# A change to a kernel

A Trainium2 kernel in Tile for eight cores. Each change is traced through the code before it is run; then its result is given, and at the end why.

## The inputs

From the reference program:

~~~python
kernel_name = 'mk_xattn_ffn_d1_seqx_r8_7f13d6'
~~~

The reference program's inputs, by name, type and shape, before any split over the cores:

~~~text
x: bfloat16 [8, 256, 256]
ctx_512: bfloat16 [8, 1601, 64]
L0_xattn_Wq: bfloat16 [2048, 256]
L0_xattn_w_kc_q: bfloat16 [16, 128, 192]
L0_xattn_w_kc_kv: bfloat16 [16, 128, 64]
L0_xattn_W_qr: bfloat16 [16, 192, 64]
L0_xattn_W_kr: bfloat16 [16, 64, 64]
L0_xattn_Wo: bfloat16 [256, 2048]
L0_ffn_in_gamma: bfloat16 [256]
L0_ffn_in_beta: bfloat16 [256]
L0_ffn_agg_w: bfloat16 [256, 256]
L0_ffn_agg_b: bfloat16 [256]
L0_ffn_pn_gamma: bfloat16 [256]
L0_ffn_pn_beta: bfloat16 [256]
L0_ffn_d1_w: bfloat16 [256, 1024]
L0_ffn_d1_b: bfloat16 [1024]
L0_ffn_d2_w: bfloat16 [1024, 256]
L0_ffn_d2_b: bfloat16 [256]
L0_ffn_bc_w: bfloat16 [256, 256]
L0_ffn_bc_b: bfloat16 [256]
L0_ffn_gate_w: bfloat16 [256, 256]
L0_ffn_gate_b: bfloat16 [256]
L0_ffn_out_gamma: bfloat16 [256]
L0_ffn_out_beta: bfloat16 [256]
~~~

## The kernel

This version passes the check below.

~~~python
import contextlib
import numpy as np
import ml_dtypes
from concourse import mybir, bass
from concourse.replica_groups import get_cc_xor_peer_info
F32 = mybir.dt.float32
BF = mybir.dt.bfloat16
I32 = mybir.dt.int32
AF = mybir.ActivationFunctionType
ALU = mybir.AluOpType
AX = mybir.AxisListType
W8 = ("core_a", "core_b", "hbm")
NCH = 13
SUM_LO, SUM_HI = 1e-30, 1e30
EPS_A = float(ml_dtypes.bfloat16(2e-6))
EPS_B = float(ml_dtypes.bfloat16(256e-6 - 127 * EPS_A))
ERF_A = [0.00022905065861350646, 0.0034082910107109506, 0.050955695062380861, 0.18520832239976145, 1.128379143519084]
ERF_B = [-1.1791602954361697e-7, 2.3547966471313185e-5, 0.0010179625278914885, 0.014070470171167667, 0.11098505178285362, 0.49746925110067538, 1.0]
def input_shard_spec():
    return {
        "x": (W8, None, None),
        "ctx_512": (W8, None, None),
        "L0_xattn_Wq": (W8, None),
        "L0_xattn_w_kc_q": (W8, None, None),
        "L0_xattn_w_kc_kv": (W8, None, None),
        "L0_xattn_W_qr": (W8, None, None),
        "L0_xattn_W_kr": (W8, None, None),
        "L0_xattn_Wo": (None, W8),
    }
def _tables():
    inv = 1.0 / 10000.0 ** (np.arange(0, 64, 2, dtype=np.float32) / np.float32(64))
    t = np.arange(1601, dtype=np.float32)
    fr = t[:, None] * inv[None, :]
    sin = np.repeat(np.sin(fr), 2, axis=-1)
    cos = np.repeat(np.cos(fr), 2, axis=-1)
    sgn = np.concatenate([-np.ones(32), np.ones(32)]).astype(np.float32)
    sin = sin * sgn[None]
    ct = np.zeros((128, NCH, 64), np.float32)
    st = np.zeros((128, NCH, 64), np.float32)
    mk = np.zeros((128, NCH), np.float32)
    for p in range(123):
        ct[p] = cos[p * 13:(p + 1) * 13]
        st[p] = sin[p * 13:(p + 1) * 13]
        mk[p] = 1
    ct[123, 11:13] = cos[1599:1601]
    st[123, 11:13] = sin[1599:1601]
    mk[123, 11:13] = 1
    a = np.concatenate([ct[:, :4].reshape(128, -1), st[:, :4].reshape(128, -1), mk], axis=1)
    b = np.concatenate([ct[:, 4:].reshape(128, -1), st[:, 4:].reshape(128, -1)], axis=1)
    return a.astype(ml_dtypes.bfloat16), b.astype(ml_dtypes.bfloat16)
def _pad_mask():
    m = np.zeros((1, NCH, 128), np.float32)
    m[0, :, 123:] = -1e30
    m[0, 11:13, 123] = 0
    o = np.zeros((128, 7, 128), np.float32)
    o[0] = m[0, 0::2]
    o[64, :6] = m[0, 1::2]
    return o.reshape(128, 896).astype(ml_dtypes.bfloat16)
def kernel(tc, ins, outs):
    nc = tc.nc
    V, A, T, G, S = nc.vector, nc.scalar, nc.tensor, nc.gpsimd, nc.sync
    g = lambda n: ins["L0_xattn_" + n]
    f = lambda n: ins["L0_ffn_" + n]
    x, ctx, out = ins["x"], ins["ctx_512"], outs[0]
    ta, tb_ = _tables()
    tabA_d = nc.inline_tensor(ta, name="ropeA")
    tabB_d = nc.inline_tensor(tb_, name="ropeB")
    idn = np.zeros((128, 130), np.float32)
    idn[:, :128] = np.eye(128)
    idn[127, 128] = 1
    neg_d = nc.inline_tensor(_pad_mask(), name="padmask")
    id_d = nc.inline_tensor(idn.astype(ml_dtypes.bfloat16), name="ident")
    ET = mybir.EngineType
    RG = [list(range(8))]
    with contextlib.ExitStack() as es:
        cst = es.enter_context(tc.sbuf_pool(name="cst", bufs=1))
        wk = es.enter_context(tc.sbuf_pool(name="wk", bufs=2))
        pp = es.enter_context(tc.sbuf_pool(name="pp", bufs=3))
        psS = es.enter_context(tc.psum_pool(name="psS", bufs=2))
        psA = es.enter_context(tc.psum_pool(name="psA", bufs=1))
        psM = es.enter_context(tc.psum_pool(name="psM", bufs=1))
        psZ = es.enter_context(tc.psum_pool(name="psZ", bufs=1))
        es.enter_context(tc.manual_schedule(engines={ET.PE, ET.DVE, ET.Activation, ET.Pool, ET.SP}))
        def c(name, shape, dt=BF):
            return cst.tile(shape, dt, name=name, tag=name)
        def w(name, shape, dt=F32):
            return wk.tile(shape, dt, name=name, tag=name)
        def pm(name, shape, dt=F32):
            return psM.tile(shape, dt, name=name, tag="m")
        def pz(name, shape, dt=F32):
            return psZ.tile(shape, dt, name=name, tag="z")
        def pS(name, shape, dt=F32):
            return psS.tile(shape, dt, name=name, tag="S")
        aall = c("aall", [128, 8, 256])
        nall = c("nall", [128, 8, 256])
        gall = c("gall", [128, 8, 256])
        evs = [c("every%d" % st, [128, 8, 256]) for st in range(2)]
        evk = c("everyk", [1, 8, 2])
        evf = c("everyf", [128, 8, 512])
        cc = es.enter_context(tc.collective(replica_groups=RG, shared_outs=[aall[:], nall[:], gall[:], evs[0][:], evs[1][:], evf[:], evk[:]], sems=7))
        s0, s1, s2 = cc.sems[0], cc.sems[1], cc.sems[4]
        ident = c("ident_sb", [128, 130])
        wq = c("wq", [128, 2, 256])
        wkq = c("wkq", [128, 2, 192])
        wqr = c("wqr", [96, 2, 2, 64])
        wkr = c("wkr", [64, 2, 64])
        wkv = c("wkv", [128, 2, 64])
        wo = c("wo", [128, 2, 256])
        xs = c("xs", [128, 2, 256])
        kv = c("kv", [128, NCH, 64])
        tabA = c("tabA", [128, 512 + NCH])
        tabB = c("tabB", [128, 9 * 128])
        warm = c("warm", [128, 512])
        nhalf = c("nhalf", [128, 1], F32)
        onesc = c("onesc", [128, 1])
        V.memset(warm[:], 0.0)
        V.memset(kv[96:128], 0.0)
        V.memset(nhalf[:], -0.5)
        G.memset(onesc[:], 1.0)
        S.dma_start(out=xs[:], in_=x[0, :, :].rearrange("(t p) d -> p t d", p=128))
        S.dma_start(out=wq[:], in_=g("Wq")[:, :].rearrange("(h k) d -> k h d", h=2))
        S.dma_start(out=wkq[:], in_=g("w_kc_q")[:, :, :].rearrange("h k q -> k h q"))
        S.dma_start(out=ident[:], in_=id_d[:, :])
        for a in range(2):
            S.dma_start(out=wqr[:, a], in_=g("W_qr")[:, 96 * a:96 * a + 96, :].rearrange("h q r -> q h r"))
        S.dma_start(out=wkr[:], in_=g("W_kr")[:, :, :].rearrange("h d r -> d h r"))
        ctxv = ctx[0, 0:1599, :].rearrange("(p c) d -> p c d", c=NCH)
        S.dma_start(out=kv[0:123, 0:4], in_=ctxv[:, 0:4, :])
        S.dma_start(out=tabA[:], in_=tabA_d[:, :])
        S.dma_start(out=kv[0:123, 4:13], in_=ctxv[:, 4:13, :])
        S.dma_start(out=kv[123:124, 11:13, :], in_=ctx[0:1, 1599:1601, :])
        S.dma_start(out=tabB[:], in_=tabB_d[:, :])
        S.dma_start(out=wkv[:], in_=g("w_kc_kv")[:, :, :].rearrange("h k d -> k h d"))
        S.dma_start(out=wo[:], in_=g("Wo")[:, :].rearrange("(t p) k -> p t k", p=128))
        gw = c("gw", [128, 2, 256])
        S.dma_start(out=gw[:], in_=f("gate_w")[:, :].rearrange("(c p) n -> p c n", p=128))
        prm = c("prm", [20, 128])
        r0 = 0
        for nm, n in (("in_gamma", 2), ("in_beta", 2), ("agg_b", 2), ("pn_gamma", 2), ("pn_beta", 2), ("d2_b", 2), ("d1_b", 8)):
            S.dma_start(out=prm[r0:r0 + n, :], in_=f(nm)[:].rearrange("(c p) -> c p", p=128))
            r0 += n
        prmT = c("prmT", [128, 20], F32)
        ing, inb, aggb, png, pnb, d2b = [prmT[:, 2 * i:2 * i + 2] for i in range(6)]
        d1b = prmT[:, 12:20]
        def ldb(name):
            t = c("b_" + name, [128, 256])
            S.dma_start(out=t[:], in_=f(name)[:].partition_broadcast(128))
            return t
        aggw = c("aggw", [128, 2, 256])
        S.dma_start(out=aggw[:], in_=f("agg_w")[:, :].rearrange("(c p) n -> p c n", p=128))
        d1w = c("d1w", [128, 2, 1024])
        S.dma_start(out=d1w[:], in_=f("d1_w")[:, :].rearrange("(c p) n -> p c n", p=128))
        d2w = c("d2w", [128, 8, 256])
        S.dma_start(out=d2w[:], in_=f("d2_w")[:, :].rearrange("(j p) n -> p j n", p=128))
        bcw = c("bcw", [128, 2, 256])
        S.dma_start(out=bcw[:], in_=f("bc_w")[:, :].rearrange("(c p) n -> p c n", p=128))
        bcb, gb, og, ob = [ldb(n) for n in ("bc_b", "gate_b", "out_gamma", "out_beta")]
        idf = ident[:, 0:128]
        accs = [psA.tile([128, 512], F32, name="acc%d" % i, tag="acc%d" % i) for i in range(2)]
        def fill(n):
            for _ in range(n):
                T.matmul(accs[0][:], lhsT=warm[:, 0:128], rhs=warm[:], start=True, stop=True)
        fill(6)
        xn = c("xn", [128, 2, 256])
        mvx = c("mvx", [128, 2, 2], F32)
        stx = c("stx", [128, 2, 6], F32)
        rsx = c("rsx", [128, 2], F32)
        eps5 = c("eps5", [128, 1], F32)
        for t in range(2):
            V.bn_stats(stx[:, t, :], xs[:, t, :])
        for t in range(2):
            V.bn_aggr(mvx[:, t, :], stx[:, t, :])
        V.tensor_scalar(rsx[:], mvx[:, :, 1], 1e-5, None, ALU.add)
        G.tensor_tensor(rsx[:], rsx[:], nhalf[:].to_broadcast([128, 2]), ALU.pow)
        kvr = c("kvr", [128, NCH, 66])
        kvp = c("kvp", [128, 14, 64])
        tmp = c("tmp", [128, NCH, 64])
        tmp2 = c("tmp2", [128, NCH, 64])
        kvT = c("kvT", [128, 7, 128])
        q = c("q", [128, 8, 512])
        def rope(c0, c1, tab, base, n_):
            off = (c0 - base) * 64
            m_ = (c1 - c0) * 64
            cos = tab[:, off:off + m_].rearrange("p (c d) -> p c d", d=64)
            sin = tab[:, n_ * 64 + off:n_ * 64 + off + m_].rearrange("p (c d) -> p c d", d=64)
            V.tensor_tensor(tmp[:, c0:c1, 0:32], kv[:, c0:c1, 32:64], sin[:, :, 0:32], ALU.mult)
            V.tensor_tensor(tmp[:, c0:c1, 32:64], kv[:, c0:c1, 0:32], sin[:, :, 32:64], ALU.mult)
            V.tensor_tensor(tmp2[:, c0:c1, :], kv[:, c0:c1, :], cos, ALU.mult)
            V.tensor_tensor(kvp[:, c0:c1, :], tmp[:, c0:c1, :], tmp2[:, c0:c1, :], ALU.add)
        def kvtrans(k0, k1, pool):
            pk = pool("pkv", [128, k1 - k0, 128], BF)
            for k in range(k0, k1):
                T.transpose(pk[:, k - k0, :], kvp[:, 2 * k:2 * k + 2, :].rearrange("p c d -> p (c d)"), idf)
            V.tensor_copy(kvT[:, k0:k1, :], pk[:])
        pt1 = pz("pt1", [96, 2, 256])
        pt2 = pm("pt2", [96, 2, 256])
        for a, pt in ((0, pt1), (1, pt2)):
            for h in range(2):
                T.matmul(pt[:, h, :], lhsT=wkq[:, h, 96 * a:96 * a + 96], rhs=wq[:, h, :], start=(h == 0), stop=True, skip_group_check=True)
        tt_ = c("tt_", [96, 2, 2, 256])
        A.copy(tt_[:, 0], pt1[:])
        for t in range(2):
            V.tensor_scalar(xn[:, t, :], xs[:, t, :], mvx[:, t, 0:1], rsx[:, t:t + 1], ALU.subtract, ALU.mult)
        pw = pS("pw", [128, 256], BF)
        for a in range(2):
            T.transpose(pw[:, 96 * a:96 * a + 96], wqr[:, a].rearrange("q h r -> q (h r)"), ident[0:96, 0:96])
        T.transpose(pw[:, 192:256], wkr[:].rearrange("d h r -> d (h r)"), ident[0:64, 0:64])
        wT = c("wT", [128, 256])
        V.tensor_copy(wT[:], pw[:])
        A.copy(tt_[:, 1, 0], pt2[:, 0])
        V.tensor_copy(tt_[:, 1, 1], pt2[:, 1])
        px = pS("px", [128, 2, 256], BF)
        for t in range(2):
            for dc in range(2):
                T.transpose(px[:, dc, t * 128:(t + 1) * 128], xn[:, t, dc * 128:(dc + 1) * 128], idf)
        pbt = pS("pbt", [96, 2, 512])
        pbs = [pbt[:, h, 0:128].rearrange("p (a d) -> p a d", a=2) for h in range(2)]
        bT = c("bT", [96, 2, 2, 64])
        for a in range(2):
            for h in range(2):
                T.matmul(pbs[h][:, a, :], lhsT=wT[64 * h:64 * h + 64, 96 * a:96 * a + 96], rhs=wT[64 * h:64 * h + 64, 192:256],
                         start=(a == 0), stop=True, skip_group_check=True)
        xnT = c("xnT", [128, 2, 256])
        A.copy(xnT[:, 0], px[:, 0])
        V.tensor_copy(bT[:].rearrange("p h a d -> p h (a d)"), pbt[:, :, 0:128])
        A.copy(xnT[:, 1], px[:, 1])
        pa = pz("pa", [128, 2, 2, 64])
        n = 0
        for h in range(2):
            for dc in range(2):
                for a in range(2):
                    T.matmul(pa[:, dc, h, :], lhsT=tt_[:, a, h, dc * 128:(dc + 1) * 128], rhs=bT[:, h, a, :],
                             start=(n == 0), stop=(a == 1), skip_group_check=True)
                    n += 1
        amine = c("amine", [128, 2, 2, 64])
        A.copy(amine[:], pa[:])
        rope(0, 4, tabA, 0, 4)
        fill(1)
        kvtrans(0, 2, pS)
        qv = q[:, 0, :].rearrange("p (t h s) -> p t h s", t=2, h=2)
        pq0 = [pz("pq0", [128, 2, 128]), pm("pq1", [128, 2, 128])]
        for t in range(2):
            n = 0
            for h in range(2):
                for dc in range(2):
                    for du in range(2):
                        T.matmul(pq0[t][64 * du:64 * du + 64, h ^ du, :], lhsT=amine[:, dc, h, :], rhs=xnT[:, dc, t * 128:(t + 1) * 128],
                                 start=(n == 0), stop=(dc == 1), skip_group_check=True)
                    n += 1
        fill(1)
        A.copy(qv[:, 0], pq0[0][:])
        V.tensor_copy(qv[:, 1], pq0[1][:])
        nmine = c("nmine", [128, 256])
        gmine = c("gmine", [128, 256])
        aprm = c("aprm", [128, 8, 2, 2, 64])
        nn = c("nn", [128, 8, 512])
        items = []
        for gi in range(8):
            order = list(range(13)) if gi % 2 == 0 else [13] + list(range(12))
            for n, ch in enumerate(order):
                items.append((gi, ch, n == 0, n == 12))
        steps = [items[i:i + 2] for i in range(0, len(items), 2)]
        def scores(k):
            sp = pS("sp", [128, 2, 512])
            for hf, (gi, ch, _, _) in enumerate(steps[k]):
                T.matmul(sp[:, hf, :], lhsT=kvT[64 * hf:64 * hf + 64, ch // 2, :], rhs=q[64 * hf:64 * hf + 64, gi, :], start=True, stop=True)
            return sp
        sps = {0: scores(0), 1: scores(1)}
        rope(4, 8, tabB, 4, 9)
        fill(1)
        kvtrans(2, 4, pm)
        rope(8, 13, tabB, 4, 9)
        V.tensor_copy(kvp[:, 13, :], kvp[:, 12, :])
        pw_ = pz("pwo", [128, 2, 256], BF)
        for h in range(2):
            for t in range(2):
                T.transpose(pw_[:, h, t * 128:(t + 1) * 128], wo[:, t, h * 128:(h + 1) * 128], idf)
        woT = c("woT", [128, 2, 256])
        V.tensor_copy(woT[:], pw_[:])
        i0 = cc.remote_dma_broadcast_einops(aall[:], amine[:].rearrange("p a h d -> p (a h d)"), remote_sem=s0, repeat="R p f -> S p R f")
        G.tensor_copy(kvr[:, 0:4, 0:64], kvp[:, 0:4, :])
        G.tensor_copy(kvr[:, 0:NCH, 64:65], tabA[:, 512:512 + NCH].unsqueeze(2))
        pid = G.partition_id()
        slots = [None] + [((pid + j) & 7) for j in range(1, 8)]
        ctxT = c("ctxT", [128, 8, 256])
        ctxl = c("ctxl", [128, 8])
        ql = c("ql", [128, 8, 2])
        xT = c("xT", [128, 2, 256])
        gwc = c("gwc", [128, 2, 256])
        hbc = c("hbc", [128, 256], F32)
        hbcb = c("hbcb", [128, 256])
        onesb = c("onesb", [128, 128])
        s6s = [c("s6_%d" % i, [128, 9]) for i in range(2)]
        pm1 = c("pm1", [128, 2, 2], F32)
        def g_setup():
            cc.wait_inc(s0, i0, acquire=[aall[:]])
            for j in range(1, 8):
                G.tensor_copy(aprm[:, j], aall[:, bass.ds(slots[j], 1), :].rearrange("p o (a h d) -> p (o a) h d", a=2, h=2))
            kvtrans(4, 7, pm)
            yield
            pn = pz("pn", [128, 256])
            for h in range(2):
                T.matmul(pn[h * 64:(h + 1) * 64, :], lhsT=wkv[:, h, :], rhs=woT[:, h, :], start=True, stop=True, skip_group_check=True)
            V.tensor_copy(nmine[:], pn[:])
            i1 = cc.remote_dma_broadcast_einops(nall[:], nmine[:], remote_sem=s1, repeat="R p f -> S p R f")
            G.tensor_copy(nn[:, 0, 0:256], nmine[:])
            cc.wait_inc(s1, i1, acquire=[nall[:]])
            for j in range(1, 8):
                G.tensor_copy(nn[:, j, 0:256], nall[:, bass.ds(slots[j], 1), :].rearrange("p o n -> p (o n)"))
            yield
            pp_ = pz("pprm", [128, 20], BF)
            T.transpose(pp_[:], prm[:], ident[0:20, 0:20])
            V.tensor_copy(prmT[:], pp_[:])
            V.memset(onesb[:], 1.0 / 256.0)
            for s6 in s6s:
                V.memset(s6[:], 0.0)
            V.memset(s6s[1][:, 5:6], EPS_A)
            V.memset(s6s[1][0:1, 5:6], EPS_B)
            V.memset(pm1[:, 0], 1.0)
            V.memset(pm1[:, 1], -1.0)
            gb2 = c("gb2", [128, 2, 2])
            V.tensor_copy(gb2[:, :, 0], png)
            V.tensor_copy(gb2[:, :, 1], pnb)
            yield
            pcb = pz("pcb", [128, 8, 2])
            n = 0
            for j in range(8):
                for ci in range(2):
                    T.matmul(pcb[:, j, :], lhsT=d1w[:, ci, j * 128:(j + 1) * 128], rhs=gb2[:, ci, :],
                             start=(n == 0), stop=(ci == 1), skip_group_check=True)
                    n += 1
            V.tensor_copy(csn[:], pcb[:, :, 0])
            V.tensor_tensor(bbn[:], pcb[:, :, 1], d1b, ALU.add)
            yield
        csn = c("csn", [128, 8], F32)
        bbn = c("bbn", [128, 8], F32)
        tg = c("tg", [128, 2])
        rsum = c("rsum", [128, 8, 4], F32)
        oks = c("oks", [128, 2, 32], F32)
        okb = c("okb", [128, 1])
        okt = c("okt", [1, 2])
        okr = c("okr", [1, 1])
        flag = c("flag", [1, 1], I32)
        def g_setup2():
            pnt = pz("pnt", [128, 2, 2, 64])
            for dc in range(2):
                for h in range(2):
                    T.matmul(pnt[:, dc, h, :], lhsT=woT[:, h, dc * 128:(dc + 1) * 128], rhs=wkv[:, h, :], start=(dc + h == 0), stop=True, skip_group_check=True)
            nT = c("nT", [128, 2, 128])
            V.tensor_copy(nT[:], pnt[:].rearrange("p a h d -> p a (h d)"))
            yield
            pcm = pz("pcm", [128, 256])
            for dc in range(2):
                T.matmul(pcm[:], lhsT=onesb[:], rhs=gw[:, dc, :], start=(dc == 0), stop=(dc == 1))
            for dc in range(2):
                V.tensor_tensor(gwc[:, dc, :], gw[:, dc, :], pcm[:], ALU.subtract)
            yield
            pxr = pz("pxr", [128, 2, 256], BF)
            for t in range(2):
                for dc in range(2):
                    T.transpose(pxr[:, dc, t * 128:(t + 1) * 128], xs[:, t, dc * 128:(dc + 1) * 128], idf)
            V.tensor_copy(xT[:], pxr[:])
            yield
            png_ = pz("png_", [128, 256])
            for dc in range(2):
                T.matmul(png_[:], lhsT=nT[:, dc, :], rhs=gwc[:, dc, :], start=(dc == 0), stop=(dc == 1))
            V.tensor_copy(gmine[:], png_[:])
            i2 = cc.remote_dma_broadcast_einops(gall[:], gmine[:], remote_sem=s2, repeat="R p f -> S p R f")
            G.tensor_copy(nn[:, 0, 256:512], gmine[:])
            yield
            cc.wait_inc(s2, i2, acquire=[gall[:]])
            for j in range(1, 8):
                G.tensor_copy(nn[:, j, 256:512], gall[:, bass.ds(slots[j], 1), :].rearrange("p o n -> p (o n)"))
            yield
        def g_q():
            for j in range(1, 8):
                if j == 1:
                    pq = pz("pq", [128, 2, 256])
                    n = 0
                    for h in range(2):
                        for dc in range(2):
                            for du in range(2):
                                T.matmul(pq[64 * du:64 * du + 64, h ^ du, :], lhsT=aprm[:, j, dc, h, :], rhs=xnT[:, dc, :],
                                         start=(n == 0), stop=(dc == 1), skip_group_check=True)
                            n += 1
                    V.tensor_copy(q[:, j, :].rearrange("p (t h s) -> p h t s", t=2, h=2), pq[:].rearrange("p h (t s) -> p h t s", t=2))
                    yield
                    continue
                pq = pz("pq", [128, 256])
                for dc in range(2):
                    T.matmul(pq[:], lhsT=aprm[:, j, dc].rearrange("p h d -> p (h d)"), rhs=xnT[:, dc, :], start=(dc == 0), stop=(dc == 1))
                if j < 4:
                    qd = q[:, j, :].rearrange("p (t h s) -> p t h s", t=2, h=2)
                    V.tensor_copy(qd[:, :, 0], pq[:].rearrange("p (t s) -> p t s", t=2))
                else:
                    g0, sl = 4 + (j - 4) // 2, j % 2
                    qd = q[:, g0:g0 + 3:2, sl * 256:(sl + 1) * 256].rearrange("p t (h s) -> p t h s", h=2)
                    for st in range(2):
                        V.tensor_copy(qd[:, 1 - st, 0], pq[:, st * 128:(st + 1) * 128])
                S.dma_start(out=qd[64:128, :, 1], in_=qd[0:64, :, 0])
                S.dma_start(out=qd[0:64, :, 1], in_=qd[64:128, :, 0])
                yield
        def g_chain():
            plq = pm("plq", [128, 8])
            n = 0
            for j in range(8):
                for dc in range(2):
                    src = amine[:, dc] if j == 0 else aprm[:, j, dc]
                    T.matmul(plq[:, j:j + 1], lhsT=src.rearrange("p h d -> p (h d)"), rhs=xnT[:, dc, 255:256],
                             start=(n == 0), stop=(dc == 1), skip_group_check=True)
                    n += 1
            for h in range(2):
                V.tensor_copy(ql[64 * h:64 * h + 64, :, h], plq[64 * h:64 * h + 64, :])
            S.dma_start(out=ql[64:128, :, 0], in_=ql[0:64, :, 0])
            S.dma_start(out=ql[0:64, :, 1], in_=ql[64:128, :, 1])
            yield
            pls = [pm("pl0", [128, 7, 16]), pz("pl1", [128, 7, 16])]
            for k in range(13):
                hf = k % 2
                T.matmul(pls[hf][:, k // 2, :], lhsT=kvT[64 * hf:64 * hf + 64, k // 2, :], rhs=ql[64 * hf:64 * hf + 64].rearrange("p j h -> p (j h)"),
                         start=(k < 2), stop=True, skip_group_check=True)
            yield
            pl = [c("pl_0", [128, 7, 16]), c("pl_1", [128, 6, 16])]
            A.activation(pl[0][:], pls[0][:], AF.Exp)
            A.activation(pl[1][:], pls[1][:, 0:6, :], AF.Exp)
            pol = pm("pol", [16, 65])
            for k in range(NCH):
                T.matmul(pol[:], lhsT=pl[k % 2][:, k // 2, :], rhs=kvr[:, k, 0:65], start=(k == 0), stop=(k == NCH - 1))
            rl = c("rl", [16, 1], F32)
            V.reciprocal(rl[:], pol[:, 64:65])
            cl = c("cl", [16, 2, 64])
            for du in range(2):
                V.tensor_scalar(cl[:, du, :], pol[:, 0:64], rl[:], None, ALU.mult)
            yield
            pcl = pm("pcl", [128, 16], BF)
            T.transpose(pcl[:], cl[:].rearrange("p a d -> p (a d)"), ident[0:16, 0:16])
            pclv = pcl[:].rearrange("p (g h) -> p g h", h=2)
            V.tensor_copy(ctxl[0:64, :], pclv[0:64, :, 0])
            V.tensor_copy(ctxl[64:128, :], pclv[64:128, :, 1])
            yield
            yield from g_thought(lambda r: ctxl[:, r:r + 1])
        def stats(s6, v):
            V.tensor_tensor(s6[:, 3:5], v, v, ALU.mult)
            V.tensor_tensor(s6[:].rearrange("p (a b) -> p a b", b=3)[:, 0::2, 0:2], v.unsqueeze(1).to_broadcast([128, 2, 2]), pm1[:], ALU.mult)
        def g_step(th, upd):
            ps = pm("pst", [128, 24])
            T.matmul(ps[:, 0:9], lhsT=onesb[:], rhs=s6s[1][:], start=True, stop=True, skip_group_check=True)
            for j in range(4):
                for ci in range(2):
                    T.matmul(ps[:, 16 + j:17 + j], lhsT=d1w[:, ci, j * 128:(j + 1) * 128], rhs=tg[:, ci:ci + 1],
                             start=False, stop=(ci == 1), skip_group_check=True)
            mm = w("mm", [128, 3])
            V.tensor_reduce(mm[:], ps[:, 0:9].rearrange("p (a b) -> p a b", b=3), AX.X, ALU.add)
            thb = w("thb", [128, 2])
            V.tensor_tensor(thb[:], th, d2b, ALU.add)
            nv = w("nv", [128, 1])
            V.scalar_tensor_tensor(nv[:], mm[:, 0:1], mm[:, 2:3], mm[:, 1:2], ALU.mult, ALU.add)
            rs = w("rsn", [128, 1])
            G.tensor_tensor(rs[:], nv[:], nhalf[:], ALU.pow)
            yield
            for j in range(4, 8):
                for ci in range(2):
                    T.matmul(ps[:, 16 + j:17 + j], lhsT=d1w[:, ci, j * 128:(j + 1) * 128], rhs=tg[:, ci:ci + 1],
                             start=False, stop=(ci == 1), skip_group_check=True)
            hm = w("hm", [128, 8])
            V.scalar_tensor_tensor(hm[:], csn[:], mm[:, 2:3], ps[:, 16:24], ALU.mult, ALU.add)
            yield
            B = lambda nm: w(nm, [128, 8])
            hh, e, u = B("hh"), B("e"), B("u")
            V.scalar_tensor_tensor(hh[:], hm[:], rs[:], bbn[:], ALU.mult, ALU.add)
            V.tensor_scalar(e[:], hh[:], 0.7071067811865476, 3.7439211627767994, ALU.mult, ALU.min)
            V.tensor_scalar(e[:], e[:], -3.7439211627767994, None, ALU.max)
            V.tensor_tensor(u[:], e[:], e[:], ALU.mult)
            yield
            u2, u4 = B("u2"), B("u4")
            qa, qb, qc, pA, pB = B("qa"), B("qb"), B("qc"), B("pA"), B("pB")
            b0, b1, b2, b3, b4, b5, b6 = ERF_B[::-1]
            a0, a1, a2, a3, a4 = ERF_A[::-1]
            TS = lambda o, i_, m_, a_: V.tensor_scalar(o[:], i_[:], m_, a_, ALU.mult, ALU.add)
            V.tensor_tensor(u2[:], u[:], u[:], ALU.mult)
            TS(qb, u, b3, b2)
            TS(qc, u, b5, b4)
            TS(pB, u, a3, a2)
            V.tensor_tensor(u4[:], u2[:], u2[:], ALU.mult)
            V.tensor_tensor(qb[:], qb[:], u2[:], ALU.mult)
            V.scalar_tensor_tensor(qc[:], u2[:], b6, qc[:], ALU.mult, ALU.add)
            V.scalar_tensor_tensor(pB[:], u2[:], a4, pB[:], ALU.mult, ALU.add)
            TS(qa, u, b1, b0)
            TS(pA, u, a1, a0)
            yield
            V.tensor_tensor(qc[:], qc[:], u4[:], ALU.mult)
            V.tensor_tensor(pB[:], pB[:], u2[:], ALU.mult)
            V.tensor_tensor(qa[:], qa[:], qb[:], ALU.add)
            V.tensor_tensor(pA[:], pA[:], pB[:], ALU.add)
            V.tensor_tensor(qa[:], qa[:], qc[:], ALU.add)
            V.tensor_tensor(pA[:], pA[:], e[:], ALU.mult)
            V.reciprocal(qa[:], qa[:])
            hx = B("hx")
            V.tensor_scalar(hx[:], hh[:], 0.5, None, ALU.mult)
            V.tensor_tensor(pA[:], pA[:], qa[:], ALU.mult)
            hb_ = w("hb_", [128, 8], BF)
            V.scalar_tensor_tensor(hb_[:], pA[:], 1.0, hx[:], ALU.add, ALU.mult)
            yield
            pd = pm("pd", [128, 2])
            n = 0
            for co in range(2):
                for j in range(8):
                    T.matmul(pd[:, co:co + 1], lhsT=d2w[:, j, co * 128:(co + 1) * 128], rhs=hb_[:, j:j + 1],
                             start=(n == 0), stop=(j == 7), skip_group_check=True)
                    n += 1
            V.tensor_tensor(th, pd[:], thb[:], ALU.add)
            upd()
        def g_thought(col, slow=False):
            pxl = pm("pxl", [128, 2])
            for co in range(2):
                T.matmul(pxl[:, co:co + 1], lhsT=xs[:, 1, co * 128:(co + 1) * 128], rhs=ident[:, 128:129],
                         start=(co == 0), stop=False, skip_group_check=True)
            if slow:
                with tc.For_i(0, 8, 1) as r:
                    for co in range(2):
                        T.matmul(pxl[:, co:co + 1], lhsT=nn[:, bass.ds(r, 1), co * 128:(co + 1) * 128].rearrange("p o n -> p (o n)"), rhs=col(r),
                                 start=False, stop=False, skip_group_check=True)
            else:
                for co in range(2):
                    for r in range(8):
                        T.matmul(pxl[:, co:co + 1], lhsT=nn[:, r, co * 128:(co + 1) * 128], rhs=col(r),
                                 start=False, stop=(r == 7), skip_group_check=True)
            xlt = c("xlt", [128, 2], F32)
            xl = xlt[:]
            V.tensor_copy(xl, pxl[:])
            stats(s6s[0], xl)
            yield
            ps = pm("pst", [128, 9])
            T.matmul(ps[:], lhsT=onesb[:], rhs=s6s[0][:], start=True, stop=True)
            mm = w("mm", [128, 3])
            V.tensor_reduce(mm[:], ps[:].rearrange("p (a b) -> p a b", b=3), AX.X, ALU.add)
            nv = w("nv", [128, 1])
            V.scalar_tensor_tensor(nv[:], mm[:, 0:1], mm[:, 2:3], mm[:, 1:2], ALU.mult, ALU.add)
            yl = c("yl", [128, 2], F32)
            V.tensor_scalar(yl[:], xl, mm[:, 0:1], None, ALU.subtract)
            V.tensor_scalar(nv[:], nv[:], 1.0 + 1e-6, 1e-11, ALU.mult, ALU.add)
            rs = w("rsn", [128, 1])
            G.tensor_tensor(rs[:], nv[:], nhalf[:], ALU.pow)
            V.tensor_tensor(yl[:], yl[:], ing, ALU.mult)
            zb = c("zb", [128, 2])
            yield
            V.scalar_tensor_tensor(zb[:], yl[:], rs[:], inb, ALU.mult, ALU.add)
            yield
            pth = pm("pth", [128, 2])
            for co in range(2):
                for ci in range(2):
                    T.matmul(pth[:, co:co + 1], lhsT=aggw[:, ci, co * 128:(co + 1) * 128], rhs=zb[:, ci:ci + 1],
                             start=(co + ci == 0), stop=(ci == 1), skip_group_check=True)
            tht = c("tht", [128, 2], F32)
            th = tht[:]
            def upd():
                V.tensor_tensor(tg[:], th, png, ALU.mult)
                stats(s6s[1], th)
            V.tensor_tensor(th, pth[:], aggb, ALU.add)
            upd()
            if slow:
                with tc.For_i(0, 4, 1):
                    for _ in g_step(th, upd):
                        pass
            else:
                for step in range(4):
                    yield
                    yield from g_step(th, upd if step < 3 else lambda: None)
            thx = c("thx", [128, 2, 128])
            V.tensor_copy(thx[:], th.unsqueeze(2).to_broadcast([128, 2, 128]))
            yield
            pb = pm("pb", [128, 256])
            for ci in range(2):
                T.matmul(pb[:], lhsT=thx[:, ci, :], rhs=bcw[:, ci, :], start=(ci == 0), stop=(ci == 1))
            V.tensor_tensor(hbc[:], pb[:], bcb[:], ALU.add)
            V.tensor_scalar(hbc[:], hbc[:], 0.5, None, ALU.mult)
            V.tensor_copy(hbcb[:], hbc[:])
            yield
        def finish_group(gi):
            av = accs[gi % 2][:, 0:260].rearrange("p (b d) -> p b d", d=65)
            V.reciprocal(rsum[:, gi], av[:, :, 64])
            if gi == 7:
                cn = [c("cn7_%d" % k, [128, 2, 64]) for k in range(2)]
                for k in range(2):
                    V.tensor_tensor(cn[k][:], av[:, 2 * k:2 * k + 2, 0:64], rsum[:, gi, 2 * k:2 * k + 2].unsqueeze(2).to_broadcast([128, 2, 64]), ALU.mult)
                return cn
            cn = w("cn", [128, 4, 64], BF)
            V.tensor_tensor(cn[:], av[:, :, 0:64], rsum[:, gi].unsqueeze(2).to_broadcast([128, 4, 64]), ALU.mult)
            return cn
        def do_finish(gi, cn):
            pt = (pz if gi < 3 else pm)("pt", [128, 2, 128], BF)
            for k in range(2):
                T.transpose(pt[:, k, :], cn[:, 2 * k:2 * k + 2, :].rearrange("p a d -> p (a d)"), idf)
            if gi < 4:
                V.tensor_copy(ctxT[:, gi, :].rearrange("p (a d) -> p a d", a=2), pt[:])
            else:
                st = 1 if gi < 6 else 0
                sl = 4 + 2 * (gi % 2)
                V.tensor_copy(ctxT[:, sl:sl + 2, st * 128:(st + 1) * 128], pt[:])
        pzt = {}
        def zadd(st, lhsT, rhs, stop):
            zx, zg, whole = pzt[st]
            if whole is not None:
                T.matmul(whole, lhsT=lhsT, rhs=rhs, start=False, stop=stop, skip_group_check=True)
            else:
                T.matmul(zx, lhsT=lhsT, rhs=rhs[:, 0:256], start=False, stop=stop, skip_group_check=True)
                T.matmul(zg, lhsT=lhsT, rhs=rhs[:, 256:512], start=False, stop=stop, skip_group_check=True)
        def zslots(st, lo, hi):
            if st not in pzt:
                z = pz("pzt", [128, 512])
                if st == 1:
                    pzt[st] = (z[:, 0:256], z[:, 256:512], z[:])
                else:
                    pzt[st] = (z[:, 0:256], accs[0][:, 0:256], None)
                T.matmul(pzt[st][0], lhsT=idf, rhs=xs[:, st, :], start=True, stop=False, skip_group_check=True)
                for dc in range(2):
                    T.matmul(pzt[st][1], lhsT=xT[:, dc, st * 128:(st + 1) * 128], rhs=gwc[:, dc, :], start=(st == 0 and dc == 0), stop=False, skip_group_check=True)
            for r in range(lo, hi):
                zadd(st, ctxT[:, r, st * 128:(st + 1) * 128], nn[:, r, :], r == 7)
        def g_tail(st, slow=None):
            zx, zg, _ = pzt[st]
            last = st == 0 and slow is None
            mv = w("mv", [128, 2])
            s_ = w("st_", [128, 6])
            V.bn_stats(s_[:], zx)
            V.bn_aggr(mv[:], s_[:])
            rs = w("rs", [128, 1])
            V.tensor_scalar(rs[:], mv[:, 1:2], 1e-5, None, ALU.add)
            G.tensor_tensor(rs[:], rs[:], nhalf[:], ALU.pow)
            yield
            xc = w("xc", [128, 256])
            if last:
                nm = w("nm", [128, 1])
                V.tensor_scalar(nm[:], mv[:, 0:1], -1.0, None, ALU.mult)
                A.activation(xc[:], zx, AF.Identity, bias=nm[:])
            else:
                V.tensor_scalar(xc[:], zx, mv[:, 0:1], None, ALU.subtract)
            zz = w("zz", [128, 256])
            V.scalar_tensor_tensor(zz[:], zg, rs[:], gb[:], ALU.mult, ALU.add)
            if last:
                V.tensor_scalar(okt[:], pf[:].to_broadcast([1, 2]), 127.5, None, ALU.is_ge)
                ik = cc.remote_dma_broadcast_einops(evk[:], okt[:], remote_sem=cc.sems[6], repeat="R p f -> S p R f")
            yield
            xb = w("xb", [128, 256])
            if not last:
                V.tensor_tensor(xb[:], zx, ob[:], ALU.add)
            yb = w("yb", [128, 256])
            V.scalar_tensor_tensor(yb[:], xc[:], rs[:], hbc[:], ALU.mult, ALU.add)
            yield
            tz = w("tz", [128, 256], BF)
            A.activation(tz[:], zz[:], AF.Tanh, scale=0.5)
            o = w("o", [128, 256])
            ot = w("ot", [128, 256], BF)
            V.tensor_tensor(ot[:], tz[:], hbcb[:], ALU.mult)
            V.tensor_tensor(o[:], ot[:], yb[:], ALU.add)
            yield
            s2 = w("st_", [128, 6])
            V.bn_stats(s2[:], o[:])
            m2 = w("mv", [128, 2])
            V.bn_aggr(m2[:], s2[:])
            r2 = w("rs", [128, 1])
            V.tensor_scalar(r2[:], m2[:, 1:2], 1e-6, None, ALU.add)
            G.tensor_tensor(r2[:], r2[:], nhalf[:], ALU.pow)
            yield
            if last:
                V.tensor_tensor(xb[:], zx, ob[:], ALU.add)
            wv = w("wv", [128, 256])
            V.scalar_tensor_tensor(wv[:], o[:], m2[:, 0:1], og[:], ALU.subtract, ALU.mult)
            fin = w("fin%d" % st, [128, 256], BF) if slow is None else slow[:, st]
            V.scalar_tensor_tensor(fin[:], wv[:], r2[:], xb[:], ALU.mult, ALU.add)
            if slow is not None:
                yield
                return
            sm = cc.sems[2 + st]
            if st == 0:
                cc.wait_inc(cc.sems[6], ik, acquire=[evk[:]])
                V.tensor_reduce(okr[:], evk[:, :, 0], AX.X, ALU.min)
                V.tensor_scalar(flag[:], okr[:], 0.5, None, ALU.is_lt)
                for arm in tc.SwitchCoreId([ET.Pool, ET.SP]):
                    me = arm.logical % 8
                    if me:
                        to = get_cc_xor_peer_info(arm.logical, me, node_id_4=arm.node_id_4)
                        cc.remote_dma(evs[0][:, me, :], fin[:], remote_sem=sm, pid=to.peer_pid, routing_id=to.peer_routing_id, dma_engine_mask=to.peer_dma_mask)
                    else:
                        S.dma_start(out=out[0, 0:128, :], in_=fin[:])
                        got = sum(bin(get_cc_xor_peer_info(arm.logical + r, r, node_id_4=arm.node_id_4).peer_dma_mask).count("1") for r in range(1, 8))
                        cc.wait_inc(sm, got, acquire=[evs[0][:]])
                        S.dma_start(out=out[1:8, 0:128, :].rearrange("r p f -> p r f"), in_=evs[0][:, 1:8, :])
                yield
                return
            inc = cc.remote_dma_broadcast_einops(evs[st][:], fin[:], remote_sem=sm, repeat="R p f -> S p R f")
            cc.wait_inc(sm, inc, acquire=[evs[st][:]])
            S.dma_start(out=out[:, st * 128:(st + 1) * 128, :].rearrange("r p f -> p r f"), in_=evs[st][:])
            yield
        def g_z(st, lst):
            for lo, hi in lst:
                zslots(st, lo, hi)
                yield
        cns = {}
        G.tensor_copy(kvr[:, 4:8, 0:64], kvp[:, 4:8, :])
        G.tensor_copy(kvr[:, 8:13, 0:64], kvp[:, 8:13, :])
        gens = {"S": g_setup(), "U": g_setup2(), "q": g_q(), "c": g_chain(),
                "z": g_z(1, [(0, 0)] + [(i, i + 1) for i in range(8)]), "t": g_tail(1),
                "y": g_z(0, [(0, 0)] + [(i, i + 1) for i in range(6)])}
        table = {
            0: "S", 1: "S", 2: "q", 3: "S", 4: "c", 5: "q", 7: "q", 8: "c", 9: "c", 10: "cT0", 11: "cq", 12: "c",
            13: "q", 14: "c", 15: "cS", 16: "qc", 17: "T1cc", 18: "cc", 20: "q", 21: "c", 22: "Uc", 23: "ccT2", 24: "cc",
            26: "U", 27: "c", 28: "Uc", 29: "Ucc", 30: "ccU", 31: "zT3", 32: "z", 33: "c", 34: "c", 35: "zcc", 36: "T4cc", 37: "z",
            38: "z", 39: "zc", 40: "T5", 41: "zc", 42: "z", 43: "z", 44: "t", 45: "t", 46: "t", 47: "y", 48: "ty", 49: "tT6", 50: "ty", 51: "y"
        }
        def pv_item(k, P, i):
            gi, ch, first, last = steps[k][i]
            kc = 12 if ch == 13 else ch
            for b in range(4):
                ab = b ^ i
                T.matmul(accs[gi % 2][:, ab * 65:ab * 65 + 65], lhsT=P[:, i, b * 128:(b + 1) * 128], rhs=kvr[:, kc, 0:65],
                         start=(first and b == 0), stop=last, skip_group_check=True)
            if last:
                cns[gi] = finish_group(gi)
        def side(k):
            ops = iter(table.get(k, ""))
            for ch_ in ops:
                if ch_ == "T":
                    gi = int(next(ops))
                    do_finish(gi, cns[gi])
                else:
                    next(gens[ch_])
        for k in range(len(steps)):
            P = pp.tile([128, 2, 512], BF, name="P", tag="P")
            sp = sps.pop(k)
            A.activation(P[:], sp[:], AF.Exp)
            if k + 2 < len(steps):
                sps[k + 2] = scores(k + 2)
            pv_item(k, P, 0)
            pv_item(k, P, 1)
            side(k)
        for _ in gens["y"]:
            pass
        pts = [pm("pt6", [128, 128], BF), pS("pt7", [128, 128], BF)]
        for k in range(2):
            T.transpose(pts[k][:], cns[7][k][:].rearrange("p a d -> p (a d)"), idf)
        A.copy(ctxT[:, 6, 0:128], pts[0][:])
        V.tensor_copy(ctxT[:, 7, 0:128], pts[1][:])
        zslots(0, 6, 8)
        sv = rsum[:].rearrange("p g b -> p (g b)")
        V.tensor_scalar(oks[:, 0], sv, SUM_HI, None, ALU.is_le)
        V.scalar_tensor_tensor(oks[:, 1], sv, SUM_LO, oks[:, 0], ALU.is_ge, ALU.mult)
        V.tensor_reduce(okb[:], oks[:, 1], AX.X, ALU.min)
        pf = pm("pf", [1, 1])
        T.matmul(pf[:], lhsT=okb[:], rhs=onesc[:], start=True, stop=True)
        for n_, g_ in gens.items():
            left = sum(1 for _ in g_)
            assert left == 0, (n_, left)
        for _ in g_tail(0):
            pass
        bad = nc.values_load(flag[0:1, 0:1], min_val=0, max_val=1)
        with tc.If(bad > 0, preferred_fallthrough_block=False):
            negm = c("negm", [128, 7 * 128])
            S.dma_start(out=negm[:], in_=neg_d[:, :])
            one1 = c("one1", [128, 128])
            V.memset(one1[:], 1.0)
            cnB = c("cnB", [128, 2, 64])
            ctxG = c("ctxG", [128, 16, 128])
            qF = c("qF", [128, 2, 128])
            qB = c("qB", [128, 128])
            PF = c("PF", [128, NCH, 128])
            PT = c("PT", [128, NCH, 128])
            mxs = c("mxs", [128, 4], F32)
            qflat = q[:].rearrange("p g n -> p (g n)")
            with tc.For_i(0, 16, 1) as it:
                for b in range(2):
                    V.tensor_copy(qF[0:64, b], qflat[0:64, bass.ds(it * 256 + b * 128, 128)])
                    V.tensor_copy(qF[64:128, 1 - b], qflat[64:128, bass.ds(it * 256 + b * 128, 128)])
                with tc.For_i(0, 2, 1) as b:
                    V.tensor_copy(qB[:], qF[:, bass.ds(b, 1), :].rearrange("p o s -> p (o s)"))
                    ss = [pS("sA", [128, 8, 128]), pS("sB", [128, 8, 128])]
                    for hf in range(2):
                        n_, R_ = 7 - hf, slice(64 * hf, 64 * hf + 64)
                        for lo, hi in ((0, 4), (4, n_)):
                            o_ = ss[hf][:, lo:hi, :].rearrange("p c l -> p (c l)")
                            T.matmul(o_, lhsT=one1[R_, :], rhs=negm[R_, lo * 128:hi * 128], start=True, stop=False)
                            T.matmul(o_, lhsT=qB[R_, :], rhs=kvT[R_, lo:hi, :].rearrange("p c l -> p (c l)"), start=False, stop=True)
                        V.tensor_reduce(mxs[:, hf:hf + 1], ss[hf][:, 0:n_].rearrange("p c l -> p (c l)"), AX.X, ALU.max)
                    V.tensor_tensor(mxs[:, 2:3], mxs[:, 0:1], mxs[:, 1:2], ALU.max)
                    V.tensor_scalar(mxs[:, 2:3], mxs[:, 2:3], -1.0, None, ALU.mult)
                    A.activation(PF[:, 0:7], ss[0][:, 0:7], AF.Exp, bias=mxs[:, 2:3])
                    A.activation(PF[:, 7:13], ss[1][:, 0:6], AF.Exp, bias=mxs[:, 2:3])
                    tA, tB = pm("tA", [128, 8, 128], BF), pz("tB", [128, 8, 128], BF)
                    for ch in range(NCH):
                        T.transpose((tA, tB)[ch // 8][:, ch % 8, :], PF[:, ch, :], idf)
                    V.tensor_copy(PT[:, 0:8], tA[:])
                    V.tensor_copy(PT[:, 8:13], tB[:, 0:5])
                    for ch in range(NCH):
                        T.matmul(accs[0][:, 0:65], lhsT=PT[:, ch, :], rhs=kvr[:, 2 * ch if ch < 7 else 2 * ch - 13, 0:65], start=(ch == 0), stop=(ch == NCH - 1))
                    V.reciprocal(mxs[:, 3:4], accs[0][:, 64:65])
                    V.tensor_scalar(cnB[:, bass.ds(b, 1), :].rearrange("p o d -> p (o d)"), accs[0][:, 0:64], mxs[:, 3:4], None, ALU.mult)
                pt = pm("pt", [128, 128], BF)
                T.transpose(pt[:], cnB[:].rearrange("p b d -> p (b d)"), idf)
                V.tensor_copy(ctxG[:, bass.ds(it, 1), :].rearrange("p o s -> p (o s)"), pt[:])
            ctxF = c("ctxF", [128, 8, 256])
            V.tensor_copy(ctxF[:, 0:4, :], ctxG[:, 0:8, :].rearrange("p (g t) s -> p g (t s)", t=2))
            for st in range(2):
                V.tensor_copy(ctxF[:, 4:8, st * 128:(st + 1) * 128], ctxG[:, 12 - 4 * st:16 - 4 * st, :])
            for _ in g_thought(lambda r: ctxF[:, bass.ds(r, 1), 255:256].rearrange("p o s -> p (o s)"), slow=True):
                pass
            pzt.clear()
            finF = c("finF", [128, 2, 256])
            for st in (1, 0):
                zslots(st, 0, 0)
                with tc.For_i(0, 8, 1) as r:
                    zadd(st, ctxF[:, bass.ds(r, 1), st * 128:(st + 1) * 128].rearrange("p o s -> p (o s)"),
                         nn[:, bass.ds(r, 1), :].rearrange("p o n -> p (o n)"), False)
                for _ in g_tail(st, slow=finF):
                    pass
            iF = cc.remote_dma_broadcast_einops(evf[:], finF[:].rearrange("p t d -> p (t d)"), remote_sem=cc.sems[5], repeat="R p f -> S p R f")
            cc.wait_inc(cc.sems[5], iF, acquire=[evf[:]])
            for st in range(2):
                S.dma_start(out=out[:, st * 128:(st + 1) * 128, :].rearrange("r p f -> p r f"), in_=evf[:, :, st * 256:(st + 1) * 256])
~~~

## The check

Each version is built for the chip and then run in the instruction-level simulator with its race detector on. The run must end, and the outputs must be finite and agree with the reference within bounds. A version can fail by a data race, a semaphore race, a deadlock, NaN or inf, wrong values, a read of memory that it has not written, or a refusal by the build. The simulator fills memory that was never written with NaN and refuses most reads of bytes that still belong to an earlier tile. Tile gives a tile its slot at its first write; tiles of one tag take their slots in the order in which the code first writes them, while other ready work may be reordered; a deadlock over slots is found when the kernel is built.

## Change 1, to the kernel above

~~~diff
--- before.py
+++ after.py
@@ -598,13 +598,13 @@
                 sl = 4 + 2 * (gi % 2)
                 V.tensor_copy(ctxT[:, sl:sl + 2, st * 128:(st + 1) * 128], pt[:])
         pzt = {}
-        def zadd(st, lhsT, rhs, stop):
+        def zadd(st, lhsT, rhs, stop, parts=(0, 1)):
             zx, zg, whole = pzt[st]
             if whole is not None:
                 T.matmul(whole, lhsT=lhsT, rhs=rhs, start=False, stop=stop, skip_group_check=True)
             else:
-                T.matmul(zx, lhsT=lhsT, rhs=rhs[:, 0:256], start=False, stop=stop, skip_group_check=True)
-                T.matmul(zg, lhsT=lhsT, rhs=rhs[:, 256:512], start=False, stop=stop, skip_group_check=True)
+                for i in parts:
+                    T.matmul((zx, zg)[i], lhsT=lhsT, rhs=rhs[:, 256 * i:256 * i + 256], start=False, stop=stop, skip_group_check=True)
         def zslots(st, lo, hi):
             if st not in pzt:
                 z = pz("pzt", [128, 512])
@@ -615,8 +615,9 @@
                 T.matmul(pzt[st][0], lhsT=idf, rhs=xs[:, st, :], start=True, stop=False, skip_group_check=True)
                 for dc in range(2):
                     T.matmul(pzt[st][1], lhsT=xT[:, dc, st * 128:(st + 1) * 128], rhs=gwc[:, dc, :], start=(st == 0 and dc == 0), stop=False, skip_group_check=True)
-            for r in range(lo, hi):
-                zadd(st, ctxT[:, r, st * 128:(st + 1) * 128], nn[:, r, :], r == 7)
+            for part in ((0,) if pzt[st][2] is not None else (0, 1)):
+                for r in range(lo, hi):
+                    zadd(st, ctxT[:, r, st * 128:(st + 1) * 128], nn[:, r, :], r == 7, (part,))
         def g_tail(st, slow=None):
             zx, zg, _ = pzt[st]
             last = st == 0 and slow is None
@@ -625,8 +626,7 @@
             V.bn_stats(s_[:], zx)
             V.bn_aggr(mv[:], s_[:])
             rs = w("rs", [128, 1])
-            V.tensor_scalar(rs[:], mv[:, 1:2], 1e-5, None, ALU.add)
-            G.tensor_tensor(rs[:], rs[:], nhalf[:], ALU.pow)
+            G.tensor_scalar(rs[:], mv[:, 1:2], 1e-5, -0.5, ALU.add, ALU.pow)
             yield
             xc = w("xc", [128, 256])
             if last:
@@ -659,8 +659,7 @@
             m2 = w("mv", [128, 2])
             V.bn_aggr(m2[:], s2[:])
             r2 = w("rs", [128, 1])
-            V.tensor_scalar(r2[:], m2[:, 1:2], 1e-6, None, ALU.add)
-            G.tensor_tensor(r2[:], r2[:], nhalf[:], ALU.pow)
+            G.tensor_scalar(r2[:], m2[:, 1:2], 1e-6, -0.5, ALU.add, ALU.pow)
             yield
             if last:
                 V.tensor_tensor(xb[:], zx, ob[:], ALU.add)
@@ -706,7 +705,7 @@
             0: "S", 1: "S", 2: "q", 3: "S", 4: "c", 5: "q", 7: "q", 8: "c", 9: "c", 10: "cT0", 11: "cq", 12: "c",
             13: "q", 14: "c", 15: "cS", 16: "qc", 17: "T1cc", 18: "cc", 20: "q", 21: "c", 22: "Uc", 23: "ccT2", 24: "cc",
             26: "U", 27: "c", 28: "Uc", 29: "Ucc", 30: "ccU", 31: "zT3", 32: "z", 33: "c", 34: "c", 35: "zcc", 36: "T4cc", 37: "z",
-            38: "z", 39: "zc", 40: "T5", 41: "zc", 42: "z", 43: "z", 44: "t", 45: "t", 46: "t", 47: "y", 48: "ty", 49: "tT6", 50: "ty", 51: "y"
+            38: "z", 39: "zc", 40: "T5", 41: "zc", 42: "z", 43: "z", 44: "t", 45: "t", 46: "t", 47: "y", 48: "ty", 49: "tT6", 50: "tyy", 51: "y"
         }
         def pv_item(k, P, i):
             gi, ch, first, last = steps[k][i]
~~~

### Trace

1. The hunks in order.
   - `zadd` gains `parts=(0, 1)`; the split branch loops over `(zx, zg)[i]` with `rhs[:, 256*i:256*i+256]`. Banks: the `z` tag bank and `accs[0]`.
   - `zslots` loops part outside, r inside: parts `(0,)` if `pzt[st][2]` is set, else `(0, 1)`.
   - `g_tail` first statistic: the V add and Pool pow become one `G.tensor_scalar` from `mv[:, 1:2]` to `rs`.
   - `g_tail` second statistic: the same for `m2` and `r2`, constant 1e-6.
   - `table`: entry 50 goes from "ty" to "tyy".

2. Slices in `zadd`. i=0 gives `rhs[:, 0:256]` into `zx`, and i=1 gives `rhs[:, 256:512]` into `zg`. `lhsT` is [128,128], `rhs` [128,256] and the outputs [128,256] fp32, 1 KiB each. In the slow path `zadd(..., False)` uses the default, so both halves are issued. The dynamic `rhs` has been rearranged to [128,512], and a static slice of that is the same form as before.

3. Does st=1 lose or double a contribution? `pzt[1]` has whole = `z[:]`, so the part tuple is `(0,)`. Each r calls `zadd` once, and the `whole is not None` branch ignores `parts` and writes all 512 columns. There is one matmul per r, as before; (0,0) issues none. This closes.

4. st=0 by hand. The (0,0) trip issues `idf`·`xs` to `zx` with start=True, then dc=0 start=True and dc=1 start=False to `accs[0][:, 0:256]`. Trip (2,3) issues zx r=2, then zg r=2. The last call, `zslots(0, 6, 8)`, now issues zx6, zx7, zg6, zg7 with stop at r=7 on each. Can the reordering clear a running sum? The Trainium skill's PSUM page says a starting matmul clears written bits for its own bank and quadrants only. The two targets are different banks and none of these adds starts, so every add accumulates. Each bank still sees r in order 0..7.

5. May `V.bn_stats(s_[:], zx)` now run while PE still writes zg? The zx tile is the `z` bank and zg is in `accs[0]`, another bank. The same page allows different engines on different banks. The read of `zx` depends on the write zx7, which is tracked on its own tile. `zz` reads `zg` and depends on zg7. No bank conflict arises.

6. Table counts for y. `g_z(0, ...)` has 1+6 = 7 trips. Calls were at 47, 48, 50, 51 (four) with three drained afterwards; now 47, 48, 50, 50, 51 make five, and two are drained. Mapping: 47 (0,0), 48 r=0, 50 r=1 and r=2, 51 r=3, drained r=4, 5. Does any r run before its `ctxT[:, r, 0:128]` exists? r=0..3 come from `do_finish` 0..3 at steps 10, 17, 23 and 31, for both halves. r=4, 5 come from T6 at step 49 (gi=6: st=0, sl=4), before the drain. Slots 6 and 7 are written after the loop, before `zslots(0, 6, 8)`. `nn` is filled by the S and U generators, which end long before step 47.

7. Does `accs[0]` still belong to a score group at 47? Group 6 ends with item 90, which is step 45 item 0, where `finish_group(6)` reads it into `rsum` and `cn`. Steps 45 to 51 then use `accs[1]` for group 7. The start at step 47 follows the reads in tracked order. The additional y at step 50 merely adds to that bank.

8. Generator parse: `iter("tyy")` gives t, y, y, with no digit to consume. t is called at 44, 45, 46, 48, 49, 50, six times against the six yields of the st=1 tail. The final exhaustion leaves 0. y is exhausted by its drain, so `next` never meets StopIteration and the assertion on `left` holds.

9. The `z` tag with bufs=1: the st=1 tail last reads `zx` in its third part at step 46 (`xb`), and the st=0 tile is first written at 47. Neither moved. There is no cycle over the slot.

10. Operands of the new Pool instruction. `mv` is `w("mv", [128, 2])`, fp32 in SBUF; `mv[:, 1:2]` is [128,1]. `rs` is fp32 [128,1] in SBUF. The GPSIMD ban concerns PSUM, and neither operand is there, nor is `m2` or `r2`. The scalars are immediates. Pool already executes ALU.pow through `tensor_tensor`. Is the two-op tensor_scalar form with pow accepted on Pool? The Trainium skill does not say, and no printed line refuses it; this stays the residual risk.

11. Ordering of the new instruction. The writer is V `bn_aggr`, the reader Pool: a cross-engine edge on `mv` that Tile tracks and waits on. The deleted V add was the first writer of `rs`; the Pool instruction writes all 128 values now, so V's `zz` and `yb` read written bytes. Before, Pool also read and rewrote `rs` in place; that step vanishes with the add.

12. Slots in `wk`, bufs=2. Tag `rs` order: tail 1 `rs`, tail 1 `r2`, tail 0 `rs`, tail 0 `r2`. Tail 0 `rs` must wait for V's reads of tail 1 `rs` (`zz`, `yb`), which precede it. Tag `mv` has tail 1 mv, m2, tail 0 mv, m2. The release of the first now includes a Pool read, issued at step 44 in program order. Pool's earlier work does not depend on tail 0, so the wait resolves. On the Pool neighbours, the preceding instructions touch other tiles, and the okay-flag broadcast comes later and reads `okt`.

13. Values. (var+1e-5)^-0.5 and (var+1e-6)^-0.5 equal the old two instructions; the fp32 intermediate costs nothing material. Variance is nonnegative, so the pow base is positive and no NaN arises. In the If body, `g_tail(st, slow=finF)` uses the same form, and `zslots(st, 0, 0)` runs no part matmul.

14. Forecast. No ordering, slot, bank or value fault emerges. The riskiest new access is Pool's read of `mv[:, 1:2]` straight after V's `bn_aggr`, closed by the tracked edge on `mv`, which is SBUF fp32. What remains is the build accepting add then pow as a Pool tensor_scalar. A pass is expected.

Verdict before the run: it passes the check (chance of passing: 85 in 100).

### Result

The version was refused by the build.

~~~text
AssertionError: tensor_scalar on nc.gpsimd: op0=add and op1=pow must each be one of bypass, add, subtract, mult, max, min, is_equal, is_gt, is_ge, is_le, is_lt, the Pool engine's TENSOR_SCALAR op set (neuron-cc: NCC_IXCG966 "Instruction engine check failed (Pool)"; a bit-vector op pair is a Vector-engine-only form there, NCC_IBIR766). not_equal and the bit-vector ops run on nc.vector.tensor_scalar; divide, pow, mod and abs_max on neither engine's tensor_scalar
~~~

## Trying a fix

Step 10 left this open as its residual risk: whether Pool takes the two-op form. The message answers it: op0=add is in Pool's `tensor_scalar` set, op1=pow is not, and pow is on neither engine's `tensor_scalar`. Both `G.tensor_scalar` lines in `g_tail`, for `rs` and `r2`, carry that pair.

~~~diff
--- before.py
+++ after.py
@@ -627,5 +627,6 @@
             V.bn_aggr(mv[:], s_[:])
             rs = w("rs", [128, 1])
-            G.tensor_scalar(rs[:], mv[:, 1:2], 1e-5, -0.5, ALU.add, ALU.pow)
+            G.tensor_scalar(rs[:], mv[:, 1:2], 1e-5, None, ALU.add)
+            G.tensor_tensor(rs[:], rs[:], nhalf[:], ALU.pow)
             yield
             xc = w("xc", [128, 256])
@@ -660,5 +661,6 @@
             V.bn_aggr(m2[:], s2[:])
             r2 = w("rs", [128, 1])
-            G.tensor_scalar(r2[:], m2[:, 1:2], 1e-6, -0.5, ALU.add, ALU.pow)
+            G.tensor_scalar(r2[:], m2[:, 1:2], 1e-6, None, ALU.add)
+            G.tensor_tensor(r2[:], r2[:], nhalf[:], ALU.pow)
             yield
             if last:
~~~

The add alone is in the listed Pool set, and the pow returns to the `G.tensor_tensor` form with `nhalf` that the passing kernel builds. Both statistics stay wholly on Pool, as the change wanted. The new Pool pair writes and then reads `rs` or `r2` on the same partitions, an edge that Tile tracks. The remaining risk is a fault in the reordered `zslots` adds or the entry "tyy" that the refusal hid; the trace's counts and banks speak against it. Chance of passing: 88 in 100.

The patched version passed the check.

The run confirms that the build accepts `ALU.add` alone in a Pool `tensor_scalar` and `ALU.pow` in `tensor_tensor`, and that the rest of change 1 passes; the patched version was not run on a chip. The patch cures the fault for the check. It gives up the merging of two instructions into one at both places, but keeps the add and the power on Pool. The words before the run that both statistics stay wholly on Pool go too far: `bn_stats` and `bn_aggr` still run on V. Neither hunk was tested alone.

## Why change 1 failed

The build tests each op of a `tensor_scalar` on `nc.gpsimd` against a fixed set for that instruction. The rule comes from the message. Before the change, `V.tensor_scalar` carried `ALU.add` alone and the power ran as `G.tensor_tensor` with `nhalf[:]` as a tensor operand, a form that the passing build accepts.

On a chip. The build refuses this version, so no program exists and nothing reaches a chip.

The trace in hindsight. Step 10 asked the right question and left it as "the residual risk"; step 14 then forecast a pass over it. The step leaned on "Pool already executes ALU.pow through `tensor_tensor`", but acceptance by one instruction does not carry over to another.

The printed code gave a warning, though not the rule. Each -0.5 power in the kernel is a `G.tensor_tensor` against `nhalf`: for `rsx`, in `g_step`, in `g_thought` and at both places in `g_tail`. Where an epsilon is added alone, a separate `V.tensor_scalar` with `None` as its second scalar and no second op stands before it. A constant tile kept for that purpose suggests that an immediate power was not available.

The steps on `zadd`, `zslots`, the `y` counts and the generator yields recount correctly, and the patched version keeps those edits and passes. Step 13's equality of values was never reached by a run of the failing version.

To carry over. When a change folds an ALU op from `tensor_tensor` into a `tensor_scalar`, check each of op0 and op1 against that instruction's own op set on the engine that runs it. By the message, a move to `nc.vector` would not admit `pow` either. Acceptance of `pow` in `tensor_tensor` shows nothing for `tensor_scalar`.
